# A change to a kernel

A Trainium2 kernel in raw Bass. Each change is traced through the code before it is run; then its result is given, and at the end why.

## The inputs

From the reference program:

~~~python
kernel_name = 'mk_cond_seq_d4_seqx_r8_79cba3'
~~~

The reference program's inputs, by name, type and shape:

~~~text
x: float32 [32, 128, 144]
cond_1152: float32 [32, 144]
L0_cond_P: float32 [144, 64]
L0_cond_W: float32 [2016, 144]
L0_cond_b: float32 [2016]
L1_cond_qkv_w: float32 [144, 432]
L1_cond_qkv_b: float32 [432]
L1_cond_proj_w: float32 [144, 144]
L1_cond_proj_b: float32 [144]
L1_cond_fc1_w: float32 [144, 576]
L1_cond_fc1_b: float32 [576]
L1_cond_fc2_w: float32 [576, 144]
L1_cond_fc2_b: float32 [144]
L1_cond_ada_w: float32 [144, 864]
L1_cond_ada_b: float32 [864]
L2_cond_g1: float32 [1]
L2_cond_g2: float32 [1]
L2_cond_qkv_w: float32 [432, 144]
L2_cond_qkv_b: float32 [432]
L2_cond_qg: float32 [1]
L2_cond_kg: float32 [1]
L2_cond_proj_w: float32 [144, 144]
L2_cond_proj_b: float32 [144]
L2_cond_fc1_w: float32 [576, 144]
L2_cond_fc1_b: float32 [576]
L2_cond_fc2_w: float32 [144, 576]
L2_cond_fc2_b: float32 [144]
L2_cond_ada_w: float32 [864, 144]
L2_cond_ada_b: float32 [864]
L3_cond_w_adaln: float32 [144, 864]
L3_cond_b_adaln: float32 [864]
L3_cond_w_qkv: float32 [144, 432]
L3_cond_b_qkv: float32 [432]
L3_cond_w_proj: float32 [144, 144]
L3_cond_b_proj: float32 [144]
L3_cond_w_gate: float32 [144, 4]
L3_cond_w1: float32 [4, 144, 576]
L3_cond_b1: float32 [4, 576]
L3_cond_w2: float32 [4, 576, 144]
L3_cond_b2: float32 [4, 144]
~~~

## The kernel

This version passes the check below. Parts that the changes do not touch are left out, as marked.

~~~python
from contextlib import ExitStack
import numpy as np
import concourse.bass as bass
from concourse import mybir
F32 = mybir.dt.float32
BF16 = mybir.dt.bfloat16
F32R = mybir.dt.float32r
ACT = mybir.ActivationFunctionType
ALU = mybir.AluOpType
AX = mybir.AxisListType
P = 128
B = 32
T = 128
D = 144
# ... lines 15 to 18 left out
MT = 5
HL = HID - 4 * P
R = 64
E = 4
L = 3
G = 4
PAIRS = B // 2
# ... lines 26 to 31 left out
QKV_W = [3 * D, 0, 0]
SPLIT_QKV_W = [0, 3 * D, 3 * D]
MAIN_W = [QKV_W[l] + D + GATE_W[l] + EXPERTS[l] * 4 * D for l in range(L)]
TAIL_W = [QKV_W[l] + D + GATE_W[l] for l in range(L)]
# ... lines 36 to 42 stand in the diff
            return ctx.enter_context(nc.sbuf_tensor(name, shape, dt))
        def sem(name):
            return ctx.enter_context(nc.semaphore(name))
        bank = [ctx.enter_context(nc.psum_tensor(f"bank{i}", [P, 512], F32)) for i in range(8)]
        x_all = sb("x_all", [P, B, D])
        ident = sb("ident", [P, P])
        identb = sb("identb", [P, P], BF16)
        w_main = [sb(f"w_main{l}", [P, MAIN_W[l]]) for l in range(L)]
        w_tail = [sb(f"w_tail{l}", [DT + 1, TAIL_W[l]]) for l in range(L)]
        w_last = [sb(f"w_last{l}", [HL + 1, LAST_W[l]]) for l in range(L)]
        w_hi = [sb(f"w_hi{l}", [P, SPLIT_W[l]], F32R) for l in range(L)]
        w_lo = [sb(f"w_lo{l}", [P, SPLIT_W[l]], F32R) for l in range(L)]
        w_st = [sb(f"w_st{l}", [P, SPLIT_W[l]], F32R) for l in range(L)]
        mod = sb("mod", [P, L, 4, B])
        modt = sb("modt", [P, L, 4, B])
        mean_all = sb("mean_all", [P, B])
        rstd_all = sb("rstd_all", [P, B])
# ... lines 60 to 66 left out
        consts_in = sem("consts_in")
        w_in = [sem(f"w_in{l}") for l in range(L)]
        ones_ready = sem("ones_ready")
        gates_in = sem("gates_in")
        gates_out = sem("gates_out")
        scratch = nc.dram_tensor("gates_dram", [L * 2, B, D], F32, kind="Internal").ap()
        araw_dram = nc.dram_tensor("araw_dram", [B, R, R], F32, kind="Internal").ap()
        def load_gates(eng, phase):
            src = bass.AP(tensor=scratch.tensor, offset=phase * B * D, ap=[[0, P], [1, B * D]])
            eng.dma_start(gate_all[:, phase % 2].rearrange("p b d -> p (b d)"), src).then_inc(gates_in, 16)
            eng.wait_ge(gates_in, 16 * (phase + 1))
        adapter = ExitStack()
        with adapter:
            def asb(name, shape, dt=F32):
                return adapter.enter_context(nc.sbuf_tensor(name, shape, dt))
            qt = asb("qt", [P, D])
            u0 = asb("u0", [P, R])
            u1 = asb("u1", [DT, R])
            ex = asb("ex", [P, PAIRS, R])
# ... lines 86 to 88 left out
            with ExitStack() as c:
                def tsb(name, shape, dt=F32):
                    return c.enter_context(nc.sbuf_tensor(name, shape, dt))
# ... lines 92 to 124 left out
                with nc.Block() as block:
                    @block.sync
                    def _(sp):
# ... lines 128 to 142 left out
                        halves = araw_dram.rearrange("(q h) i j -> h i q j", h=2)
# ... lines 144 to 149 left out
                    def _(act):
                        act.dma_start(sk0[:, :], t["skew"][0:P]).then_inc(skew_in, 16)
                        act.dma_start(sk1[:, :], t["skew"][P:]).then_inc(skew_in, 16)
                        act.wait_ge(cond_in, 16)
                        nc.scalar.activation(th[:, :], cond[:, :], ACT.Tanh, scale=0.5).then_inc(th_done, 1)
                        for l in range(L):
                            act.dma_start(w_main[l][:, :], t[f"main{l}"]).then_inc(w_in[l], 16)
                            act.dma_start(w_tail[l][:, :], t[f"tail{l}"]).then_inc(w_in[l], 16)
                            act.dma_start(w_last[l][:, :], t[f"last{l}"]).then_inc(w_in[l], 16)
                        for g in range(L * 2):
                            act.wait_ge(gate_mm, g + 1)
                            f = ACT.Tanh if g // 2 == 1 else ACT.Copy
                            nc.scalar.activation(gates[:, g, :], bank[2 + g // 3][0:B, (g % 3) * D:(g % 3 + 1) * D], f).then_inc(gate_ev, 1)
                        for n in range(0, 8, 2):
                            act.wait_ge(raw_mm, n + 1)
                            nc.scalar.copy(araw[:, n * 512:(n + 1) * 512], bank[4 + n % 4][0:B, :]).then_inc(raw_ev_act, 1)
                    @block.vector
                    def _(dve):
# ... lines 168 to 171 left out
                        dve.wait_ge(consts_in, 16 * 8)
                        nc.vector.tensor_copy(identb[:, :], ident[:, :]).then_inc(ones_set, 1)
                        dve.wait_ge(th_done, 1)
                        nc.vector.scalar_tensor_tensor(out=sil[:, :], in0=th[:, :], scalar=1.0, in1=cond[:, :], op0=ALU.add, op1=ALU.mult).then_inc(sil_done, 1)
# ... lines 176 to 179 left out
                        for which in range(4):
                            dve.wait_ge(ada_done, 1)
                            one = float(which % 2)
                            nc.vector.tensor_scalar(mod[:, :, which, :], bank[0][:, 0:L * 4 * B].rearrange("p (l w b) -> p l w b", l=L, w=4)[:, :, which, :], one, None, ALU.add).then_inc(mod_ev, 1)
                            nc.vector.tensor_scalar(modt[:, :, which, :], bank[1][:, 0:L * 4 * B].rearrange("p (l w b) -> p l w b", l=L, w=4)[:, :, which, :], one, None, ALU.add).then_inc(mod_ev, 1)
# ... lines 185 to 188 left out
                        nc.vector.scalar_tensor_tensor(out=ex[:, :, :], in0=ex[:, :, :], scalar=2.0 ** -DOUBLINGS,
                                                       in1=sign[:, :].unsqueeze(1).to_broadcast([P, PAIRS, R]), op0=ALU.mult, op1=ALU.mult).then_inc(mod_ev, 1)
                        dve.wait_ge(mod_ev, 9)
                    @block.tensor
                    def _(pe):
# ... lines 194 to 206 left out
                        for g in range(L * 2):
# ... lines 208 to 216 left out
                        for n in range(8):
                            if n >= 4:
                                pe.wait_ge(raw_ev_dve if n % 2 else raw_ev_act, (n - 4) // 2 + 1)
# ... lines 220 to 225 stand in the diff
                def tsem(name):
# ... lines 227 to 234 stand in the diff
                reduced = tsem("reduced")
                row_done = tsem("row_done")
                chain = tsem("chain")
                nrm2_done = tsem("nrm2_done")
                nrm_done = tsem("nrm_done")
# ... lines 240 to 246 stand in the diff
                first_ev = tsem("first_ev")
                hi_done = tsem("hi_done")
# ... lines 249 to 255 stand in the diff
                y, z = ez, ew
                for k in range(TERMS - 1, 0, -1):
                    for h in range(2):
                        units.append(((ident, ex), ey, y, z, 1 / k, h, len(units) - 1))
                    y, z = z, y
                for h in range(2):
                    units.append((None, y, None, z, 1.0, h, len(units) - 1))
                e, et, spare, spare_t = y, z, ex, ey
                for s in range(DOUBLINGS):
                    start = len(units)
                    for h in range(2):
                        before = start - 1 + h if s == 0 else start - 2 + 2 * h
                        units.append(((twice, e), et, e, spare, 1.0, h, before))
                        units.append(((twice, et), e, et, spare_t, 1.0, h, before))
                    e, et, spare, spare_t = spare, spare_t, e, et
                assert e is ez and et is ew
                parts, todo = [[] for _ in range(R + 1)], []
                for u, unit in enumerate(units):
# ... lines 274 to 280 left out
                with nc.Block() as block:
                    @block.sync
                    def _(sp):
                        for l in range(L):
                            sp.dma_start(w_raw[l][:, 0, :], t[f"split{l}"]).then_inc(w_in[l], 16)
                            sp.dma_start(w_raw[l][:, 1, :], t[f"stack{l}"]).then_inc(w_in[l], 16)
                    @block.gpsimd
                    def _(pool):
                        for k in range(R):
                            pool.wait_ge(nrm2_done, k + 1)
                            pool.wait_ge(ones_ready, 1)
                            nc.gpsimd.tensor_tensor(nrm, nrm2, phalf[0:R, :], ALU.pow).then_inc(nrm_done, 1)
                        for l in range(L):
                            pool.wait_ge(hi_done, 2 * l + 2)
                            if l:
                                pool.wait_ge(lo_done, 3 * l)
                            nc.gpsimd.tensor_tensor(w_lo[l][:, :], w_raw[l][:, 0, :], w_hi[l][:, :], ALU.subtract).then_inc(lo_done, 1)
                            for i, r in enumerate((slice(32, 64), slice(96, 128))):
                                pool.wait_ge(lo_done, 3 * l + 1 + i)
                                nc.gpsimd.tensor_tensor(w_st[l][r, :], w_raw[l][r, 1, :], w_st[l][r, :], ALU.subtract).then_inc(lo_done, 1)
                        pool.wait_ge(lo_done, 3 * L)
                    @block.scalar
                    def _(act):
# ... lines 304 to 312 stand in the diff
                            nc.scalar.copy(w_st[l][:, :], w_raw[l][:, 1, :]).then_inc(hi_done, 1)
                        act.wait_ge(unit_ev, len(units))
                    @block.tensor
                    def _(pe):
                        def part(u, q):
                            added, lhs, rhs, _, _, h, before = units[u]
                            dst = bank[2 + u % 6]
                            if q is None or (q == 0 and added is None):
                                pe.wait_ge(first_ev, 3)
                                if before > 0:
                                    pe.wait_ge(unit_ev, before)
                            if q is None:
                                nc.tensor.matmul(dst[:, :], added[0][:, :], halves(added[1], h), start=True, stop=False)
                                return
                            for half in range(2):
                                rows = slice(half * R, (half + 1) * R)
                                mm = nc.tensor.matmul(dst[rows, q * R:(q + 1) * R], lhs[rows, h * HALF + q, :], ident[rows, rows] if rhs is None else rhs[rows, h * HALF + q, :],
                                                      start=added is None, stop=added is None or q == HALF - 1)
                            if q == HALF - 1:
                                mm.then_inc(unit_mm, 1)
                        for k in range(R):
                            for u, q in parts[k]:
                                part(u, q)
                            pe.wait_ge(reduced, k + 1)
                            nc.tensor.matmul(bank[k % 2][0:R, 0:D], ident[0:R, k:k + 1].to_broadcast([R, R]), qa[:, :], start=True, stop=True).then_inc(row_done, 1)
                        for u, q in parts[R]:
                            part(u, q)
                        pe.wait_ge(back, 2 * R + 3)
                        nc.tensor.transpose(bank[0][:, 0:R], qt[0:R, 0:P], ident[0:R, 0:R])
                        nc.tensor.transpose(bank[0][0:DT, R:2 * R], qt[0:R, P:D], ident[0:R, 0:R]).then_inc(ut_mm, 1)
                    @block.vector
                    def _(dve):
                        nc.vector.tensor_copy(qa[:, :], qt[0:R, :]).then_inc(reduced, 1)
                        for k in range(R):
                            done = k * STEPS
                            v = vs[:, k, :]
# ... lines 349 to 372 stand in the diff
                            dve.wait_ge(setup_qr, k + 1)
                            nc.vector.memset(qa[:, k:k + 1], 0.0).then_inc(reduced, 1)
                        nc.vector.memset(qt[:, :], 0.0).then_inc(back, 1)
                        dve.wait_ge(back, R + 1)
                        nc.vector.tensor_copy(qt[0:R, 0:R], ident[0:R, 0:R]).then_inc(back, 1)
# ... lines 378 to 386 stand in the diff
                            nc.vector.scalar_tensor_tensor(out=qt[0:R, :], in0=vs[:, k, :], scalar=coef, in1=qt[0:R, :], op0=ALU.mult, op1=ALU.add).then_inc(back, 1)
                        dve.wait_ge(back, 2 * R + 2)
                        nc.vector.tensor_copy(qt[R:P, :], qt[0:R, :]).then_inc(back, 1)
                        dve.wait_ge(ut_mm, 1)
# ... lines 391 to 396 stand in the diff
                def tsem(name):
                    return c.enter_context(nc.semaphore(name))
                xc = tsb("xc", [P, 2, 2, D])
                yc = tsb("yc", [P, 2, R])
# ... lines 401 to 414 left out
                with nc.Block() as block:
                    @block.gpsimd
                    def _(pool):
                        def stage(q, u):
                            nc.gpsimd.tensor_copy(xc[:, u, :, :], x_all[:, bass.ds(q * 2, 2), :]).then_inc(staged, 1)
                            nc.gpsimd.tensor_copy(yc[:, u, :], ew[:, q, :]).then_inc(staged, 1)
                        stage(0, 0)
                        stage(1, 1)
                        with nc.gpsimd.Fori(1, PAIRS // 2) as i:
                            for u in range(2):
                                pool.wait_ge(ones_ready, 1)
                                pool.wait_ge(x_done, i * 2 - 1 + u)
                                stage(i * 2 + u, u)
                    @block.tensor
                    def _(pe):
# ... lines 430 to 454 left out
                    def _(act):
                        with nc.scalar.Fori(0, PAIRS // 2) as i:
                            for u in range(2):
                                n = i * 2 + u
                                act.wait_ge(z_mm, n + 1)
                                nc.scalar.copy(zt[:, u, :], bank[2][:, 0:T])
                                nc.scalar.copy(bm[:, u, :], bank[3][:, 0:D]).then_inc(z_done, 1)
                    @block.vector
                    def _(dve):
                        with nc.vector.Fori(0, PAIRS // 2) as i:
                            for u in range(2):
# ... lines 466 to 476 left out
                                nc.vector.bn_stats(stats[:, 0, :], x_all[:, n * 2, :])
                                nc.vector.bn_stats(stats[:, 1, :], x_all[:, n * 2 + 1, :]).then_inc(st_done, 1)
# ... lines 479 to 483 left out
                                nc.vector.tensor_copy(mean_all[:, bass.ds(n * 2, 2)], aggr[:, :, 0])
                                nc.vector.tensor_scalar(var_all[:, bass.ds(n * 2, 2)], aggr[:, :, 1], 1e-6, None, ALU.add).then_inc(rs_done, 1)
                        dve.wait_ge(rs_done, PAIRS)
        gate_all = sb("gate_all", [P, 2, B, D])
        with nc.Block() as block:
            @block.sync
            def _(sp):
                load_gates(sp, 0)
                load_gates(sp, 1)
            @block.gpsimd
# ... lines 494 to 499 stand in the diff
                dve.wait_ge(ms, count + 1)
                nc.vector.tensor_scalar(var_all[:, bass.ds(b, 1)], both[:, 1:2], 1e-24 / D, None, ALU.max).then_inc(done, 1)
            else:
                nc.vector.tensor_copy(mean_all[:, bass.ds(b, 1)], both[:, 0:1])
                nc.vector.tensor_scalar(var_all[:, bass.ds(b, 1)], both[:, 1:2], 1e-6, None, ALU.add).then_inc(done, 1)
        with ExitStack() as c:
            def tsb(name, shape, dt=F32):
                return c.enter_context(nc.sbuf_tensor(name, shape, dt))
# ... lines 508 to 540 left out
            with nc.Block() as block:
                @block.tensor
                def _(pe):
                    def step(b, u, front=True, middle=True, sums=True, last=True):
# ... lines 545 to 560 left out
                        if last:
                            pe.wait_ge(S["y_done"], b * 2 - 2)
                            if not isinstance(b, int) or b > 2:
                                pe.wait_ge(S["upd_done"], b - 2)
# ... lines 565 to 576 left out
                def _(act):
                    def step(b, u, front=True, middle=True, sums=True, last=True):
                        w = 1 - u
                        if last:
                            act.wait_ge(S["y_mm"], b - 1)
                            nc.scalar.copy(at0[:, u, :], b_ty[:, 0:T]).then_inc(S["y_done"], 1)
                            nc.scalar.copy(at1[0:DT, u, :], b_ty[0:DT, T:2 * T]).then_inc(S["y_done"], 1)
                        if middle:
                            act.wait_ge(S["sub_done"], b + 1)
                            nc.scalar.activation(prob[:, u, :, :], score[:, u, :, :], ACT.Exp, scale=SM).then_inc(S["exp_done"], 1)
                        if front:
                            if sums:
                                act.wait_ge(S["pv_done"], b)
                            act.wait_ge(S["qkv_mm"], b + 2)
                            nc.scalar.copy(qkv[:, w, :], b_mm[:, 0:3 * D]).then_inc(S["qkv_done"], 1)
                    drive(nc.scalar, step)
                @block.gpsimd
                def _(pool):
                    def step(b, u, front=True, middle=True, sums=True, last=True):
                        w = 1 - u
                        if middle:
                            pool.wait_ge(S["exp_done"], b + 1)
                            if sums and last:
                                pool.wait_ge(S["pvsum_mm"], b - 1)
                            nc.gpsimd.tensor_tensor(pv_prod[:, u, :, :, :], prob[:, u, :, :].rearrange("p h k -> p k h").unsqueeze(3).to_broadcast([P, H, H, DH]),
                                                    qkv[:, u, 2 * D:3 * D].rearrange("p (k d) -> p k d", d=DH).unsqueeze(2).to_broadcast([P, H, H, DH]), ALU.mult).then_inc(S["pv_done"], 1)
                        if last:
                            pool.wait_ge(S["var_new"], b - 1)
                            nc.gpsimd.tensor_tensor(rstd_all[:, bass.ds(b - 2, 1)], var_all[:, bass.ds(b - 2, 1)], mhalf[:, :], ALU.pow).then_inc(S["rstd_new"], 1)
                    drive(nc.gpsimd, step)
                    pool.wait_ge(S["rstd_new"], B)
                @block.sync
                def _(sp):
                    def step(b, u, front=True, middle=True, sums=True, last=True):
                        if not sums:
                            return
                        w = 1 - u
                        sp.wait_ge(S["out_done"], b)
                        sp.dma_start(turned[b - 1].rearrange("h t d -> t h d"), out_h[:, w, :].rearrange("p (h d) -> p h d", d=DH)).then_inc(S["turn_out"], 16)
                        sp.wait_ge(S["turn_out"], b * 16)
                        sp.dma_start(y[:, w, :], turned[b - 1].rearrange("h t d -> (h t d)").rearrange("(p q) -> p q", q=D)).then_inc(S["turn_in"], 16)
                    drive(nc.sync, step)
                @block.vector
                def _(dve):
                    def step(b, u, front=True, middle=True, sums=True, last=True):
                        w = 1 - u
                        nb = b + 1
                        if front:
                            nc.vector.tensor_scalar(hn[:, w, :], x_all[:, nb, :], mean_all[:, bass.ds(nb, 1)], rstd_all[:, bass.ds(nb, 1)], ALU.subtract, ALU.mult).then_inc(S["hn_done"], 1)
# ... lines 626 to 630 left out
                        if front:
                            dve.wait_ge(S["ht_mm"], b + 2)
                            nc.vector.tensor_scalar(ht0[:, w, :], b_tp[:, 0:T], mod[:, 0, 1, bass.ds(nb, 1)], mod[:, 0, 0, bass.ds(nb, 1)], ALU.mult, ALU.add).then_inc(S["ht_done"], 1)
                            nc.vector.tensor_scalar(ht1[0:DT, w, :], b_tp[0:DT, T:2 * T], modt[0:DT, 0, 1, bass.ds(nb, 1)], modt[0:DT, 0, 0, bass.ds(nb, 1)], ALU.mult, ALU.add).then_inc(S["ht_done"], 1)
                        if middle:
                            dve.wait_ge(S["qk_done"], b + 1)
                            nc.vector.tensor_reduce(score[:, u, :, :], qk_prod[:, :, :, :], AX.X, ALU.add).then_inc(S["score_done"], 1)
# ... lines 638 to 644 left out
                        if middle:
                            dve.wait_ge(S["score_done"], b + 1)
                            nc.vector.tensor_reduce(top[:, :], score[:, u, :, :], AX.X, ALU.max).then_inc(S["max_done"], 1)
                            dve.wait_ge(S["max_done"], b + 1)
                            nc.vector.tensor_tensor(score[:, u, :, :], score[:, u, :, :], top[:, :].unsqueeze(2).to_broadcast([P, H, H]), ALU.subtract).then_inc(S["sub_done"], 1)
                        if last:
                            pb = b - 2
                            dve.wait_ge(S["proj_mm"], b - 1)
                            nc.vector.tensor_tensor(upd[:, u, :], b_pj[:, 0:D], gate_all[:, 0, pb, :], ALU.mult).then_inc(S["upd_done"], 1)
                            dve.wait_ge(S["upd_done"], b - 1)
                            nc.vector.tensor_tensor(x_all[:, pb, :], x_all[:, pb, :], upd[:, u, :], ALU.add).then_inc(S["x_new"], 1)
                            dve.wait_ge(ones_ready, 1)
                            dve.wait_ge(S["x_new"], b - 1)
                            nc.vector.bn_stats(stats[:, u, :], x_all[:, pb, :]).then_inc(S["stat_done"], 1)
# ... lines 659 to 663 left out
                        if middle:
                            dve.wait_ge(S["exp_done"], b + 1)
                            nc.vector.tensor_reduce(rsum[:, u, :], prob[:, u, :, :], AX.X, ALU.add).then_inc(S["sum_done"], 1)
                            dve.wait_ge(S["sum_done"], b + 1)
                            nc.vector.reciprocal(rsum[:, u, :], rsum[:, u, :]).then_inc(S["rsum_done"], 1)
                    nc.vector.memset(ht1[:, :, :], 1.0).then_inc(S["set"], 1)
                    nc.vector.memset(at1[:, :, :], 1.0).then_inc(S["set"], 1)
                    dve.wait_ge(S["set"], 2)
# ... lines 672 to 677 stand in the diff
        S = {k: sem("a_" + k) for k in names}
        bank_hs = [bank[0:2], bank[2:4]]
        b_t, b_mm, b_tp, b_ov = bank[4], bank[5], bank[6], bank[7]
        tp16 = b_tp[:, :].bitcast(BF16).rearrange("p (c t) -> p c t", t=T)
        tk16 = b_ov[:, :].bitcast(BF16).rearrange("p (c t) -> p c t", t=T)
        t16 = b_t[:, :].bitcast(BF16).rearrange("p (c t) -> p c t", t=T)
        def attention(l):
            with ExitStack() as c:
                def tsb(name, shape, dt=F32):
                    return c.enter_context(nc.sbuf_tensor(name, shape, dt))
# ... lines 688 to 711 left out
                with nc.Block() as block:
                    @block.vector
                    def _(dve):
                        nc.vector.memset(hn_st[:, :, :, :], 0.0).then_inc(S["set_done"], 1)
                        nc.vector.memset(at1[:, :], 1.0).then_inc(S["set_done"], 1)
                        nc.vector.memset(va[:, :, :, :], 0.0).then_inc(S["set_done"], 1)
                        nc.vector.memset(stack[:, :, :, :], 0.0).then_inc(S["set_done"], 1)
                        for s in range(2):
                            nc.vector.tensor_scalar(gq[:, s * H:(s + 1) * H], gain[:, 2 + s:3 + s].to_broadcast([P, H]), DH ** 0.5, None, ALU.mult).then_inc(S["set_done"], 1)
                        dve.wait_ge(S["set_done"], 8 * (l - 1) + 6)
                        nc.vector.memset(va[:, :, :, DH:DH + 1], 1.0).then_inc(S["set_done"], 1)
                        nc.vector.memset(stack[:, 2, :, PIECES * DH:PIECES * DH + 2], 1.0).then_inc(S["set_done"], 1)
                        dve.wait_ge(S["set_done"], 8 * l)
# ... lines 725 to 745 left out
                with nc.Block() as block:
                    @block.sync
                    def _(sp):
                        load_gates(sp, 2 * l + 1)
                    @block.tensor
                    def _(pe):
# ... lines 752 to 843 left out
                    def _(act):
# ... lines 845 to 901 left out
                    def _(pool):
# ... lines 903 to 928 left out
                    def _(dve):
                        def step(b, u, A=True, B_=True, C=True, D_=True, F=True, N=True):
# ... lines 931 to 989 left out
                            if F:
                                dve.wait_ge(S["proj_mm"], n - 1)
                                nc.vector.tensor_tensor(upd[:, u, :], b_mm[:, 0:D], gate_all[:, 0, b - 2, :], ALU.mult).then_inc(S["upd_done"], 1)
# ... lines 993 to 996 left out
                                nc.vector.bn_stats(stats[:, u, :], x_all[:, b - 2, :]).then_inc(S["stat_done"], 1)
# ... lines 998 to 1007 left out
        def mlp(l):
            experts = E if l == 2 else 1
# ... lines 1010 to 1016 left out
            with ExitStack() as c:
                def tsb(name, shape, dt=F32):
                    return c.enter_context(nc.sbuf_tensor(f"m{l}_{name}", shape, dt))
# ... lines 1020 to 1051 left out
                def width(m):
                    return P if m < MT - 1 else HL
                with nc.Block() as block:
                    @block.tensor
                    def _(pe):
                        def step(g, u, second=True, front=True, products=True, stats_of_last=True):
                            n = g + base
                            w = 1 - u
                            def fc1(e):
                                for m in range(MT):
# ... lines 1062 to 1068 stand in the diff
                                    nc.tensor.matmul(dst, w_hi[l][:, c], hi[:, u, 0, :], start=True, stop=False)
                                    nc.tensor.matmul(dst, w_lo[l][:, c], hi[:, u, 0, :], start=False, stop=False)
# ... lines 1071 to 1079 stand in the diff
                                        wt = w_main[l][:, off2 + (e * 4 + m) * D:off2 + (e * 4 + m + 1) * D] if m < MT - 1 else w_last[l][:, e * D:(e + 1) * D]
                                        mm = nc.tensor.matmul(b_fc2[s // 2][:, (s % 2) * D:(s % 2 + 1) * D], hid[0:k, e % 2 if experts > 1 else u, m, s * T:(s + 1) * T], wt,
                                                              start=(m == 0), stop=(m == MT - 1))
                                    if s % 2:
# ... lines 1084 to 1102 left out
                            if products:
                                pe.wait_ge(S["lo_done"], 2 * n + 2)
                                fc1(0)
                                if experts > 1:
# ... lines 1107 to 1109 left out
                            if products and experts > 1:
# ... lines 1111 to 1114 left out
                            if products and experts > 1:
                                fc2(1)
                                fc1(3)
# ... lines 1118 to 1123 stand in the diff
                            return b_fc1[j]
                        drive(nc.tensor, step)
                    @block.scalar
                    def _(act):
                        def step(g, u, second=True, front=True, products=True, stats_of_last=True):
# ... lines 1129 to 1136 left out
                            if products:
                                for e in range(experts):
                                    for m in range(MT):
                                        tile = (n * experts + e) * MT + m
                                        j = (u * experts * MT + e * MT + m) % 4 if (2 * experts * MT) % 4 == 0 else (u * 2 + m) % 4
                                        if m == 0:
                                            if experts > 1 and (not isinstance(n, int) or n * experts + e >= 2):
                                                act.wait_ge(S["set"], 2)
                                                act.wait_ge(S["fc2_mm"], (n * experts + e) * 2 - 2)
# ... lines 1146 to 1148 left out
                                        nc.scalar.activation(hid[0:width(m), e % 2 if experts > 1 else u, m, :], b_fc1[j][0:width(m), :], gelu).then_inc(S["gelu_done"], 1)
# ... lines 1150 to 1159 left out
                    def _(pool):
                        def step(g, u, second=True, front=True, products=True, stats_of_last=True):
                            n = g + base
                            w = 1 - u
                            if front:
                                pool.wait_ge(S["hi_done"], n + 2)
                                nc.gpsimd.tensor_tensor(lo[:, w, :], h[:, 0, :], hi[:, w, 0, :], ALU.subtract).then_inc(S["lo_done"], 1)
                                pool.wait_ge(S["lo_done"], 2 * n + 3)
                                low = slice(2 * 32, P)
                                nc.gpsimd.tensor_tensor(hi[low, w, 1, :], h[low, 1, :], hi[low, w, 1, :], ALU.subtract).then_inc(S["lo_done"], 1)
                                pool.wait_ge(S["lo_done"], 2 * n + 4)
                            if stats_of_last and l < 2:
                                pool.wait_ge(S["var_new"], n * G)
                                nc.gpsimd.tensor_tensor(rstd_all[:, bass.ds((g - 1) * G, G)], var_all[:, bass.ds((g - 1) * G, G)], mhalf[:, :].to_broadcast([P, G]), ALU.pow).then_inc(S["rstd_new"], 1)
                        drive(nc.gpsimd, step)
                        if l < 2:
                            pool.wait_ge(S["rstd_new"], base + groups)
                    @block.sync
                    def _(sp):
                        if l < 2:
                            load_gates(sp, phase + 1)
                        else:
                            def step(g, u, second=True, front=True, products=True, stats_of_last=True):
                                n = g + base
                                if products:
                                    sp.wait_ge(S["x_new"], n + 1)
                                    sp.dma_start(t["out"][bass.ds(g * G, G)].rearrange("b t d -> t b d"), x_all[:, bass.ds(g * G, G), :]).then_inc(S["stored"], 16)
                            drive(nc.sync, step)
                            sp.wait_ge(S["stored"], groups * 16)
                    @block.vector
                    def _(dve):
                        def step(g, u, second=True, front=True, products=True, stats_of_last=True):
# ... lines 1192 to 1225 left out
                            if second:
                                for s in range(G):
                                    q = g * G + 2 * G + s
                                    for dst, src in ((hn[:, s, :], x_all[:, q, 0:P]),
                                                     (hn_st[:, s, :, 0:DT], x_all[:, q, P:D].unsqueeze(1).to_broadcast([P, 4, DT]))):
                                        if l == 1:
                                            nc.vector.tensor_scalar(dst, src, rstd_all[:, bass.ds(q, 1)], gain[:, 1:2], ALU.mult, ALU.mult).then_inc(S["hn_done"], 1)
                                        else:
                                            nc.vector.tensor_scalar(dst, src, mean_all[:, bass.ds(q, 1)], rstd_all[:, bass.ds(q, 1)], ALU.subtract, ALU.mult).then_inc(S["hn_done"], 1)
                            if front and l == 2:
# ... lines 1236 to 1243 left out
                                nc.vector.tensor_reduce(tops[:, :], lg[:, :, :], AX.X, ALU.max).then_inc(S["sel_done"], 1)
                                dve.wait_ge(S["sel_done"], step_of + 3)
                                nc.vector.tensor_tensor(cmp2[:, :, :, :], cmp2[:, :, :, :], below[:, :, :].unsqueeze(1).to_broadcast([P, G, E, E]), ALU.mult).then_inc(S["sel_done"], 1)
                                nc.vector.tensor_tensor(lg[:, :, :], lg[:, :, :], tops[:, :].unsqueeze(2).to_broadcast([P, G, E]), ALU.subtract).then_inc(S["route"], 1)
                                dve.wait_ge(S["sel_done"], step_of + 4)
                                nc.vector.tensor_tensor(cmp[:, :, :, :], cmp[:, :, :, :], cmp2[:, :, :, :], ALU.add).then_inc(S["sel_done"], 1)
                                dve.wait_ge(S["sel_done"], step_of + 5)
                                nc.vector.tensor_reduce(sel[:, :, :], cmp[:, :, :, :], AX.X, ALU.add).then_inc(S["sel_done"], 1)
# ... lines 1252 to 1255 left out
                                nc.vector.tensor_reduce(tops[:, :], wts[:, w, :, :], AX.X, ALU.add).then_inc(S["sel_done"], 1)
                                dve.wait_ge(S["sel_done"], step_of + 8)
                                nc.vector.reciprocal(tops[:, :], tops[:, :]).then_inc(S["sel_done"], 1)
# ... lines 1259 to 1277 left out
                            if products:
                                take(experts - 1)
                                xs = x_all[:, bass.ds(g * G, G), :]
                                dve.wait_ge(S["upd_done"], (n * experts + experts) * 2)
                                if experts > 1:
                                    nc.vector.tensor_tensor(upd[:, :, :], upd[:, :, :], gate_all[:, 1, bass.ds(g * G, G), :], ALU.mult).then_inc(S["gated"], 1)
                                    dve.wait_ge(S["gated"], n + 1)
                                nc.vector.tensor_tensor(xs, xs, upd[:, :, :], ALU.add).then_inc(S["x_new"], 1)
                        nc.vector.memset(hn_st[:, :, :, :], 0.0).then_inc(S["set"], 1)
                        nc.vector.memset(hid[:, :, MT - 1, :], 1.0).then_inc(S["set"], 1)
# ... lines 1288 to 1293 left out
                        else:
                            dve.wait_ge(S["set"], 2 + 2 * (l == 1))
                        drive(nc.vector, step)
                        if l == 2:
# ... lines 1298 to 1307 stand in the diff
        return np.concatenate([w, b[None]], 0)
    def fc2(w, b):
        main = w[:4 * P].reshape(4, P, D).transpose(1, 0, 2).reshape(P, 4 * D)
        return main, np.concatenate([w[4 * P:], b[None]], 0)
# ... lines 1312 to 1365 left out
~~~

## The check

Each version is built for the chip and then run in the instruction-level simulator with its race detector on. The run must end, and the outputs must be finite and agree with the reference within bounds. A version can fail by a data race, a semaphore race, a deadlock, NaN or inf, wrong values, a read of memory that it has not written, or a refusal by the build. The simulator fills memory that was never written with NaN and refuses most reads of bytes that still belong to an earlier tile.

## Change 1, to the kernel above

~~~diff
--- before.py
+++ after.py
@@ -36,7 +36,7 @@
 SPLIT_W = [SPLIT_QKV_W[l] + EXPERTS[l] * HID for l in range(L)]
 LAST_W = [D, D, E * D]
 W_LOADED = 5 * 16
-def program(nc, t):
+def program(nc, t, stop=99):
     ctx = ExitStack()
     with ctx:
         def sb(name, shape, dt=F32):
@@ -220,6 +220,16 @@
                             nc.tensor.matmul(bank[4 + n % 4][0:B, :], sc0[:, :], sk0[:, n * 512:(n + 1) * 512], start=True, stop=False)
                             nc.tensor.matmul(bank[4 + n % 4][0:B, :], sc1[:, :], sk1[:, n * 512:(n + 1) * 512], start=False, stop=True).then_inc(raw_mm, 1)
             w_raw = [asb(f"w_raw{l}", [P, 2, SPLIT_W[l]]) for l in range(L)]
+            if stop == 0:
+                with nc.Block() as block:
+                    @block.sync
+                    def _(sp):
+                        sp.dma_start(t["dbg"][0:P, 0:PAIRS * R], ex[:, :, :].rearrange("p a b -> p (a b)")).then_inc(consts_in, 16)
+                        sp.dma_start(t["dbg"][0:P, 2048:2048 + L * 4 * B], mod[:, :, :, :].rearrange("p a b c -> p (a b c)")).then_inc(consts_in, 16)
+                        sp.wait_ge(consts_in, 16 * 10)
+                        for l in range(L):
+                            sp.wait_ge(w_in[l], W_LOADED)
+                return
             with ExitStack() as c:
                 def tsb(name, shape, dt=F32):
                     return c.enter_context(nc.sbuf_tensor(name, shape, dt))
@@ -227,8 +237,8 @@
                     return c.enter_context(nc.semaphore(name))
                 vs = tsb("vs", [R, R, D])
                 inv_t = tsb("inv_t", [R, R])
-                junk = tsb("junk", [R, D])
-                junk2 = tsb("junk2", [R, D])
+                prod = tsb("prod", [R, D])
+                square = tsb("square", [R, D])
                 acc = tsb("acc", [R, 16])
                 nrm2, dot, half_sign, signed, w, tt, coef, nrm = (acc[:, j:j + 1] for j in range(8))
                 qa = tsb("qa", [R, D])
@@ -240,7 +250,7 @@
                 setup_qr = tsem("setup_qr")
                 back = tsem("back")
                 ut_mm = tsem("ut_mm")
-                STEPS = 9
+                STEPS = 8
                 twice = tsb("twice", [P, P])
                 unit_mm = tsem("unit_mm")
                 unit_ev = tsem("unit_ev")
@@ -249,7 +259,7 @@
                 lo_done = tsem("lo_done")
                 HALF = PAIRS // 2
                 TERMS = 7
-                GAP_PAIRS = 7
+                GAP_PAIRS = 6
                 def halves(m, h):
                     return m[:, h * HALF:(h + 1) * HALF, :].rearrange("p q j -> p (q j)")
                 units = []
@@ -304,9 +314,16 @@
                         nc.scalar.mul(ey[:, :, :], ex[:, :, :], -1.0).then_inc(first_ev, 1)
                         nc.scalar.mul(ez[:, :, :], ex[:, :, :], 1 / TERMS).then_inc(first_ev, 1)
                         nc.scalar.mul(twice[:, :], ident[:, :], 2.0).then_inc(first_ev, 1)
-                        for u, (_, _, _, result, scale, h, _) in enumerate(units):
-                            act.wait_ge(unit_mm, u + 1)
-                            nc.scalar.mul(halves(result, h), bank[2 + u % 6][:, :], scale).then_inc(unit_ev, 1)
+                        for k in range(R + 1):
+                            for u, q in parts[k]:
+                                if q == HALF - 1:
+                                    act.wait_ge(unit_mm, u + 1)
+                                    nc.scalar.mul(halves(units[u][3], units[u][5]), bank[2 + u % 6][:, :], units[u][4]).then_inc(unit_ev, 1)
+                            if k < R:
+                                act.wait_ge(chain, k * STEPS + 1)
+                                if k:
+                                    act.wait_ge(nrm_done, k)
+                                nc.scalar.activation(square[:, :], vs[:, k, :], ACT.Square, accum_out=nrm2).then_inc(nrm2_done, 1)
                         for l in range(L):
                             act.wait_ge(w_in[l], W_LOADED)
                             nc.scalar.copy(w_hi[l][:, :], w_raw[l][:, 0, :]).then_inc(hi_done, 1)
@@ -349,24 +366,21 @@
                             dve.wait_ge(row_done, k + 1)
                             nc.vector.tensor_copy(v, bank[k % 2][0:R, 0:D]).then_inc(chain, 1)
                             dve.wait_ge(chain, done + 1)
-                            nc.vector.tensor_tensor(junk[:, :], v, v, ALU.mult).then_inc(chain, 1)
-                            nc.vector.tensor_tensor(junk2[:, :], v, qa[:, :], ALU.mult).then_inc(chain, 1)
-                            dve.wait_ge(chain, done + 2)
-                            nc.vector.tensor_reduce(nrm2, junk[:, :], AX.X, ALU.add).then_inc(nrm2_done, 1)
+                            nc.vector.tensor_tensor(prod[:, :], v, qa[:, :], ALU.mult).then_inc(chain, 1)
+                            nc.vector.tensor_scalar(half_sign, vs[:, k, k:k + 1], 0.0, 0.5, ALU.is_ge, ALU.subtract).then_inc(chain, 1)
                             dve.wait_ge(chain, done + 3)
-                            nc.vector.tensor_reduce(dot, junk2[:, :], AX.X, ALU.add).then_inc(chain, 1)
-                            nc.vector.tensor_scalar(half_sign, vs[:, k, k:k + 1], 0.0, 0.5, ALU.is_ge, ALU.subtract).then_inc(chain, 1)
-                            dve.wait_ge(chain, done + 5)
+                            nc.vector.tensor_reduce(dot, prod[:, :], AX.X, ALU.add).then_inc(chain, 1)
+                            dve.wait_ge(chain, done + 4)
                             dve.wait_ge(nrm_done, k + 1)
                             nc.vector.scalar_tensor_tensor(out=signed, in0=nrm, scalar=2.0, in1=half_sign, op0=ALU.mult, op1=ALU.mult).then_inc(chain, 1)
-                            dve.wait_ge(chain, done + 6)
+                            dve.wait_ge(chain, done + 5)
                             nc.vector.tensor_tensor(vs[:, k, k:k + 1], vs[:, k, k:k + 1], signed, ALU.add).then_inc(chain, 1)
                             nc.vector.scalar_tensor_tensor(out=w, in0=qa[:, k:k + 1], scalar=signed, in1=dot, op0=ALU.mult, op1=ALU.add)
+                            dve.wait_ge(chain, done + 6)
+                            nc.vector.tensor_tensor(tt, vs[:, k, k:k + 1], signed, ALU.mult).then_inc(chain, 1)
                             dve.wait_ge(chain, done + 7)
-                            nc.vector.tensor_tensor(tt, vs[:, k, k:k + 1], signed, ALU.mult).then_inc(chain, 1)
+                            nc.vector.reciprocal(inv_t[:, k:k + 1], tt).then_inc(chain, 1)
                             dve.wait_ge(chain, done + 8)
-                            nc.vector.reciprocal(inv_t[:, k:k + 1], tt).then_inc(chain, 1)
-                            dve.wait_ge(chain, done + 9)
                             nc.vector.scalar_tensor_tensor(out=coef, in0=w, scalar=-1.0, in1=inv_t[:, k:k + 1], op0=ALU.mult, op1=ALU.mult).then_inc(back, 1)
                             dve.wait_ge(back, k + 1)
                             nc.vector.scalar_tensor_tensor(out=qa[:, :], in0=v, scalar=coef, in1=qa[:, :], op0=ALU.mult, op1=ALU.add).then_inc(setup_qr, 1)
@@ -378,9 +392,9 @@
                         for i in range(R):
                             k = R - 1 - i
                             dve.wait_ge(back, R + 2 + i)
-                            nc.vector.tensor_tensor(junk[:, :], vs[:, k, :], qt[0:R, :], ALU.mult).then_inc(chain, 1)
+                            nc.vector.tensor_tensor(prod[:, :], vs[:, k, :], qt[0:R, :], ALU.mult).then_inc(chain, 1)
                             dve.wait_ge(chain, i * 3 + (R * STEPS + 1))
-                            nc.vector.tensor_reduce(dot, junk[:, :], AX.X, ALU.add).then_inc(chain, 1)
+                            nc.vector.tensor_reduce(dot, prod[:, :], AX.X, ALU.add).then_inc(chain, 1)
                             dve.wait_ge(chain, i * 3 + (R * STEPS + 2))
                             nc.vector.scalar_tensor_tensor(out=coef, in0=dot, scalar=-1.0, in1=inv_t[:, k:k + 1], op0=ALU.mult, op1=ALU.mult).then_inc(chain, 1)
                             dve.wait_ge(chain, i * 3 + (R * STEPS + 3))
@@ -391,6 +405,16 @@
                         nc.vector.tensor_copy(u0[:, :], bank[0][:, 0:R]).then_inc(ut_mm, 1)
                         nc.vector.tensor_copy(u1[:, :], bank[0][0:DT, R:2 * R]).then_inc(ut_mm, 1)
                         dve.wait_ge(ut_mm, 3)
+            if stop == 1:
+                with nc.Block() as block:
+                    @block.sync
+                    def _(sp):
+                        sp.dma_start(t["dbg"][0:P, 0:D], qt[:, :]).then_inc(consts_in, 16)
+                        sp.dma_start(t["dbg"][0:P, 256:256 + R], u0[:, :]).then_inc(consts_in, 16)
+                        sp.wait_ge(consts_in, 16 * 10)
+                        for l in range(L):
+                            sp.wait_ge(w_in[l], W_LOADED)
+                return
             with ExitStack() as c:
                 def tsb(name, shape, dt=F32):
                     return c.enter_context(nc.sbuf_tensor(name, shape, dt))
@@ -494,6 +518,17 @@
             def _(pool):
                 nc.gpsimd.tensor_tensor(rstd_all[:, :], var_all[:, :], mhalf[:, :].to_broadcast([P, B]), ALU.pow).then_inc(ones_ready, 1)
                 pool.wait_ge(ones_ready, 6)
+        if stop == 3:
+            with nc.Block() as block:
+                @block.sync
+                def _(sp):
+                    sp.dma_start(t["out"].rearrange("b t d -> t b d"), x_all[:, :, :]).then_inc(consts_in, 16)
+                    sp.dma_start(t["dbg"][0:P, 0:B], mean_all[:, :]).then_inc(consts_in, 16)
+                    sp.dma_start(t["dbg"][0:P, B:2 * B], rstd_all[:, :]).then_inc(consts_in, 16)
+                    sp.wait_ge(consts_in, 16 * 11)
+                    for l in range(L):
+                        sp.wait_ge(w_in[l], W_LOADED)
+            return
         def variance(dve, rms, both, b, done, ms, count):
             if rms:
                 nc.vector.scalar_tensor_tensor(out=both[:, 1:2], in0=both[:, 0:1], scalar=both[:, 0:1], in1=both[:, 1:2], op0=ALU.mult, op1=ALU.add).then_inc(ms, 1)
@@ -672,6 +707,17 @@
                     drive(nc.vector, step)
                     dve.wait_ge(S["var_new"], B)
                     dve.wait_ge(S["rsum_done"], B)
+        if stop == 4:
+            with nc.Block() as block:
+                @block.sync
+                def _(sp):
+                    sp.dma_start(t["out"].rearrange("b t d -> t b d"), x_all[:, :, :]).then_inc(consts_in, 16)
+                    sp.dma_start(t["dbg"][0:P, 0:B], mean_all[:, :]).then_inc(consts_in, 16)
+                    sp.dma_start(t["dbg"][0:P, B:2 * B], rstd_all[:, :]).then_inc(consts_in, 16)
+                    sp.wait_ge(consts_in, 16 * 11)
+                    for l in range(L):
+                        sp.wait_ge(w_in[l], W_LOADED)
+            return
         names = ("hn_done ht_mm ht_done qkv_mm qkv_done square_done ssum_done rq_done qkn_done high_done va_done rest_done "
                  "midp_done low_done hi_done lo_done qs_mm qs_done ks_mm ks_done s_mm max_done neg_done q2_mm q2_done st_mm exp_done "
                  "pv_mm ot_done back_mm rsum_done at_done at_mm at_ev proj_mm upd_done x_new stat_done aggr_done var_new rstd_new ms_done set_done").split()
@@ -1062,7 +1108,7 @@
                                     t_done = (n * experts + e) * MT + m
                                     if not isinstance(n, int) or t_done >= 4:
                                         pe.wait_ge(S["set"], 2)
-                                        pe.wait_ge(S["gelu_done"], t_done - 3)
+                                        pe.wait_ge(S["gelu_done"], t_done - 3 + WARM)
                                     o = off1 + e * HID + m * P
                                     dst = b_fc1_of(t_done_mod(g, u, e, m))[0:width(m), :]
                                     c = slice(o, o + width(m))
@@ -1071,9 +1117,9 @@
                                     nc.tensor.matmul(dst, w_hi[l][:, c], lo[:, u, :], start=False, stop=False)
                                     nc.tensor.matmul(dst, w_st[l][:, c], hi[:, u, 1, :], start=False, stop=True).then_inc(S["fc1_mm"], 1)
                             def fc2(e):
-                                pe.wait_ge(S["gelu_done"], (n * experts + e + 1) * MT)
+                                pe.wait_ge(S["gelu_done"], (n * experts + e + 1) * MT + WARM)
                                 if not isinstance(n, int) or n or e:
-                                    pe.wait_ge(S["upd_done"], (n * experts + e) * 2)
+                                    pe.wait_ge(S["upd_done"], (n * experts + e) * 2 + WARM2)
                                 for s in range(G):
                                     for m in range(MT):
                                         k = P if m < MT - 1 else HL + 1
@@ -1118,6 +1164,7 @@
                                 fc2(2)
                             if products:
                                 fc2(experts - 1)
+                        WARM = WARM2 = 0
                         def t_done_mod(g, u, e, m):
                             return (u * experts * MT + e * MT + m) % 4 if (2 * experts * MT) % 4 == 0 else (u * 2 + m) % 4
                         def b_fc1_of(j):
@@ -1298,10 +1345,29 @@
                             dve.wait_ge(S["x_new"], groups)
                         else:
                             dve.wait_ge(S["var_new"], base * G + B)
+        def store_all(extra):
+            with nc.Block() as block:
+                @block.sync
+                def _(sp):
+                    sp.dma_start(t["out"].rearrange("b t d -> t b d"), x_all[:, :, :]).then_inc(consts_in, 16)
+                    sp.dma_start(t["dbg"][0:P, 0:B], mean_all[:, :]).then_inc(consts_in, 16)
+                    sp.dma_start(t["dbg"][0:P, B:2 * B], rstd_all[:, :]).then_inc(consts_in, 16)
+                    sp.wait_ge(consts_in, 16 * 11)
+                    sp.wait_ge(gates_in, 16 * extra)
+                    for l in range(L):
+                        sp.wait_ge(w_in[l], W_LOADED)
         mlp(0)
+        if stop == 5:
+            return store_all(3)
         attention(1)
+        if stop == 6:
+            return store_all(4)
         mlp(1)
+        if stop == 7:
+            return store_all(5)
         attention(2)
+        if stop == 8:
+            return store_all(6)
         mlp(2)
 def lay_out(x):
     def wb(w, b):
~~~

### Trace

1. The diff, hunk by hunk.
- `program` gains `stop=99`.
- A `stop == 0` block is added that stores `ex` and `mod` to `t["dbg"]`.
- `junk`/`junk2` become `prod`/`square`, same shape [R, D].
- `STEPS` goes from 9 to 8 and `GAP_PAIRS` from 7 to 6.
- ScalarE's unit evacuations are regrouped by `parts[k]`; a `Square` activation with `accum_out=nrm2` is added per k, incrementing `nrm2_done`.
- VectorE's QR loop loses the square and its reduction; `half_sign` moves earlier and the `chain` numbers shift.
- The back loop uses `prod`.
- Blocks for `stop` 1, 3 and 4 are added, then `WARM`/`WARM2` in the MLP waits, then `store_all` and stops 5 to 8.

2. Are the `stop` blocks reached? The printed default is 99 and every test is against 0, 1 or 3 to 8. If the caller, which is not printed, leaves the default, none is emitted, so `t["dbg"]` is never looked up. `store_all` is only a definition.

3. `WARM = WARM2 = 0` is assigned in the enclosing tensor function after `step` is defined and before `drive(nc.tensor, step)`. The closure finds both names. `t_done - 3 + 0` and `(n * experts + e) * 2 + 0` are the old values.

4. Recount of `chain` for one k with done = 8k. The copy to `v` gives +1, the `prod` product +2, `half_sign` +3, `dot` +4, `signed` +5, the `vs[:, k, k:k+1]` update +6, `tt` +7, the reciprocal +8. `w` carries no increment and `coef` increments `back`. That makes 8, so `STEPS = 8` fits. For k=0 the values run 1..8, for k=31 249..256, for k=63 505..512. The back loop then waits for 512 + 3i + 1, and its `prod` product gives 513 at i=0. The counts agree.

5. VectorE reads after writes.
- `prod` and `half_sign` follow `wait_ge(chain, done + 1)`, so `v` has landed.
- `dot` follows done+3 and reads `prod`.
- `signed` follows done+4 and `nrm_done` k+1, so `half_sign` and `nrm` are ready.
- The `vs` update and `w` follow done+5; `dot` was covered at done+4.
- `tt` follows done+6, the reciprocal done+7, `coef` done+8.

`w` has no semaphore of its own. Between it and `coef` stand `tt` and the reciprocal, both waited for. VectorE is a strict FIFO, and the Trainium skill (VectorE: DVE Perf Modes) says one intervening Vector operation removes the measured stale read. Two completed ones stand there, as before the change.

6. Could the new ScalarE read of `vs[:, k, :]` meet VectorE's write of `vs[:, k, k:k+1]`? The read starts after `act.wait_ge(chain, k * STEPS + 1)`, the copy's own increment. The write follows `wait_ge(nrm_done, k + 1)`; GPSIMD increments that after waiting `nrm2_done` k+1, which the Square posts on completion. The path is Square, pow, `signed`, update: a full chain.

7. `nrm2` changes writer from VectorE to ScalarE. Its reader is GPSIMD's pow for k. The Square for k+1 waits `nrm_done` k+1 through `if k: act.wait_ge(nrm_done, k)`, so the old value has been read. At k=0 there is no earlier reader. The same wait orders successive writes of `square` and `nrm2`, since `nrm_done` k follows `nrm2_done` k. `square` has no other user in the printed loops.

8. Could `nrm` be overwritten by pow k before VectorE's `signed` of k-1 has read it? Pow k waits for the Square of k, which waits for chain 8k+1. That increment comes from a copy issued after VectorE had waited for `signed` of k-1 at 8(k-1)+5. Ordered, though now through ScalarE instead of directly.

9. Semaphore meaning. `nrm2_done` is incremented by one engine only, once per k: 64 in all, and GPSIMD waits for 1..64. `chain` is incremented by VectorE alone, and ScalarE's wait for 8k+1 cannot be met by anything but that copy, because each earlier step was waited for.

10. Deadlock: ScalarE now blocks inside the unit sequence. TensorE at k issues `parts[k]`, then waits `reduced` k+1, then issues the row. ScalarE at k evacuates the units that end in `parts[k]`, then waits for the copy of row k.
- k=0: ScalarE first posts `first_ev` three times; row 0 needs only VectorE's initial `reduced`; then the Square runs.
- Middle, k=30: a unit in `parts[30]` may wait `unit_ev >= before`. In a series step `before` is u-1, so units through u-2. In a doubling, the h=1 units wait for `start`, at most u-2 units finished plus nothing later. Those units ended in `parts[0..30]`. Before their evacuation ScalarE has only Squares up to 29, whose rows TensorE has already issued, and VectorE's work on them needs no unit.
- k=64: `parts[R]` is evacuated with no Square, then come the weight copies.

Every edge points backward in the common order, so no cycle appears. Does a unit split across gaps matter? ScalarE takes it only where `q == HALF - 1`, the same part at which TensorE increments `unit_mm`.

11. Are all units evacuated, in order? The lines that fill `parts` are left out. The old loop waited for `unit_mm` u+1 in index order, consistent with sequential filling. `GAP_PAIRS = 6` puts fewer pairs in each gap; whether the final list takes the remainder is not visible. Evacuation follows the list either way, and the bank `2 + u % 6` and scale come from the same `units[u]`.

12. PSUM reuse: unit u overwrites unit u-6's bank. Its wait needs at least u-3 evacuations (doubling index start+3 waits for `start`), so u-6 is drained. The Square touches SBUF only; banks 0 and 1 stay between TensorE and VectorE.

13. Operands of the Square: fp32 SBUF input [64, 144], output `square` [64, 144], accumulator column [64, 1] of `acc`. The Trainium skill (ScalarE activation tables) says the accumulator output sums fp32 results along the free dimension, which is the squared row norm, and lists an error budget of 1 ULP for square (ScalarE: Activation LUTs). Whether the sum restarts per instruction is not stated there; the ordinary meaning of `accum_out` is one sum per instruction. SBUF use is unchanged, since the two tiles were only renamed.

14. Weighing: no fault was found. The riskiest new access is ScalarE's write of `nrm2` against GPSIMD's earlier read, closed by `act.wait_ge(nrm_done, k)`; next is the interleaved wait order, closed by the shared `parts` order. Remaining doubt lies in the unseen filling of `parts` and the accumulator's restart. The forecast is a pass.

Verdict before the run: it passes the check (chance of passing: 87 in 100).

### Result

The version passed the check.

## Why change 1 passed

A near version failed with a data race:

~~~text
PsumBankConflict: PSUM bank conflict (core 0): Activation READ(bank0) and the earlier DVE READ(bank0) both use PSUM bank 0, partitions 0-31, and nothing orders them: the earlier instruction is DVE instruction #23 and engine Activation is only synchronized with DVE instructions through #22.
Prior Instruction I-1946 : DVE TensorCopy wait:S[row_done]>=1 out=[dt.float32@vs_set:[[9216, 64], [1, 144]]] in=[dt.float32@bank0_set:[[512, 64], [1, 144]]]  update:S[chain]++1
[cut]
~~~

From that version to this one:

~~~diff
--- before.py
+++ after.py
@@ -260,5 +260,5 @@
                 HALF = PAIRS // 2
                 TERMS = 7
-                GAP_PAIRS = 7
+                GAP_PAIRS = 6
                 def halves(m, h):
                     return m[:, h * HALF:(h + 1) * HALF, :].rearrange("p q j -> p (q j)")
@@ -321,8 +321,8 @@
                                     nc.scalar.mul(halves(units[u][3], units[u][5]), bank[2 + u % 6][:, :], units[u][4]).then_inc(unit_ev, 1)
                             if k < R:
-                                act.wait_ge(row_done, k + 1)
+                                act.wait_ge(chain, k * STEPS + 1)
                                 if k:
                                     act.wait_ge(nrm_done, k)
-                                nc.scalar.activation(square[:, :], bank[k % 2][0:R, 0:D], ACT.Square, accum_out=nrm2).then_inc(nrm2_done, 1)
+                                nc.scalar.activation(square[:, :], vs[:, k, :], ACT.Square, accum_out=nrm2).then_inc(nrm2_done, 1)
                         for l in range(L):
                             act.wait_ge(w_in[l], W_LOADED)
~~~

The place most likely to break was the norm's new engine. TensorE puts row k in `bank[k % 2]`, and VectorE evacuates it with `nc.vector.tensor_copy(v, bank[k % 2][0:R, 0:D])` after `row_done`.

In the near version ScalarE also waited for `row_done` k+1 (and, for k > 0, for `nrm_done` k), not for the copy, and squared the same PSUM bank. Both engines were released by one increment. The message names Activation READ(bank0) and the earlier DVE READ(bank0), I-1946 with `S[row_done]>=1`, and says that nothing orders them.

The rule, from the message and from the Trainium skill (PSUM): two different engines on one bank and quadrant need an order, even when both only read. The skill reports a measured `PSUM_COLLISION` for ScalarE-read against VectorE-read.

Here ScalarE waits `act.wait_ge(chain, k * STEPS + 1)`, the copy's own increment, and reads `vs[:, k, :]` in SBUF. The wait orders it after the copy, and the new operand takes ScalarE off banks 0 and 1. The later write of `vs[:, k, k:k+1]` sits behind `nrm_done`, which follows the Square. `STEPS = 8` matches the eight `chain` increments per k, so the threshold names the copy. The diff also lowers `GAP_PAIRS` from 7 to 6; that only moves units, which use banks 2 to 7, so it does not bear on this conflict. None of these edits was run alone.

The trace in hindsight. The forecast was right. Step 12 holds the deciding fact, "The Square touches SBUF only"; steps 4, 6 and 9 show that 8k+1 is the copy's increment and that the later `vs` update waits for the Square. Step 14 ranked `nrm2` as the riskiest access, while the near run failed on the bank that step 12 covered in one line. Step 11 rested on the left-out filling of `parts`, and step 13 took the restart of `accum_out` from its ordinary meaning. The pass settles both for the simulator, not for the chip.

To carry over. When work on a matmul result moves to a second engine, check whether both engines now read the PSUM bank after the same matmul increment. Two reads by different engines in one bank and quadrant need an order, or the second engine can read the SBUF copy after the copy's own increment.
